# A change to a kernel

A Trainium2 kernel in raw Bass. Each change is traced through the code before it is run; then its result is given, and at the end why.

## The inputs

From the reference program:

~~~python
kernel_name = 'mk_conv_attn_hybrid_d2_conv_nchw768_r4_b6fe8a'
~~~

The reference program's inputs, by name, type and shape:

~~~text
x: float32 [4, 192, 16, 16]
L0_conv_w1: float32 [2, 8, 24, 24]
L0_conv_b1: float32 [2, 8, 24]
L0_conv_w2: float32 [2, 8, 24, 24]
L0_conv_b2: float32 [2, 8, 24]
L1_attn_w_qkv: float32 [192, 576]
L1_attn_b_qkv: float32 [576]
L1_attn_w_proj: float32 [192, 192]
L1_attn_b_proj: float32 [192]
L1_ffn_w_gate: float32 [192, 16]
L1_ffn_expert_bias: float32 [16]
L1_ffn_wg: float32 [16, 192, 384]
L1_ffn_wu: float32 [16, 192, 384]
L1_ffn_wd: float32 [16, 384, 192]
L1_ffn_swg: float32 [192, 384]
L1_ffn_swu: float32 [192, 384]
L1_ffn_swd: float32 [384, 192]
~~~

## The kernel

This version passes the check below. Parts that the changes do not touch are left out, as marked.

~~~python
from contextlib import ExitStack
import numpy as np
import concourse.bass as bass
from concourse import mybir
F32 = mybir.dt.float32
BF16 = mybir.dt.bfloat16
F16 = mybir.dt.float16
F32R = mybir.dt.float32r
I32 = mybir.dt.int32
U32 = mybir.dt.uint32
ALU = mybir.AluOpType
ACT = mybir.ActivationFunctionType
AX = mybir.AxisListType
B, C, H, W = 4, 192, 16, 16
N = H * W
TOK = B * N
# ... lines 17 to 27 left out
HEADS, HD = 12, 16
QUAD = 4
QUADS = HEADS // QUAD
# ... lines 31 to 33 left out
SCALE = HD ** -0.5
# ... lines 35 to 47 left out
MAIN = 37856
LATE = 3
BEFORE = 3
SPECTRAL = 2 * 2 * 768 + 3 * N + 4 * C + 3 * B * C + GROUPS * 2 * GC + 2 * GROUPS * B * MODES + B * (2 * C + IM - GC) + GROUPS * 129 + 4 * MODES
# ... lines 52 to 72 left out
def constants():
# ... lines 74 to 77 left out
    forward = np.concatenate([np.cos(angle), -np.sin(angle)], 1) / np.sqrt(N)
    twice = np.where((k2.ravel() == 0) | (k2.ravel() == W // 2), 1.0, 2.0)[:, None]
    real, imag = twice * np.cos(angle).T / np.sqrt(N), -twice * np.sin(angle).T / np.sqrt(N)
    order = np.arange(N).reshape(N // 4, 4).T.ravel()
    inverse = np.zeros((128, 3, N))
# ... lines 83 to 94 left out
    before = (p[:, None] < p[None, :]) * 1.0
# ... lines 96 to 100 left out
F_IDENT = F_INV + 3 * N
# ... lines 102 to 106 left out
def program(nc, a, out):
    ctx = ExitStack()
    with ctx:
        def sb(name, shape, dt=F32):
            return ctx.enter_context(nc.sbuf_tensor(name, shape, dt))
        def sem(name):
            return ctx.enter_context(nc.semaphore(name))
# ... lines 114 to 123 left out
        before, ones, upto = cb[:, 0:128], cb[:, 128:256], cb[0:E, 256:256 + E]
# ... lines 125 to 130 left out
        v_bias = sb("v_bias", [128, QUADS])[:, :]
        tok = sb("tok", [128, NT, C])
        tok_b = sb("tok_b", [128, NT, C])
        main = sb("main", [128, MAIN])
        at = [0]
        def carve(cols, start=None):
            at[0] = (at[0] if start is None else start) + cols
            assert at[0] <= MAIN, at[0]
            return main[:, at[0] - cols:at[0]]
        img = carve(2 * 768, E * GU - SPECTRAL).rearrange("p (q f) -> p q f", q=2)
        x_res = carve(2 * 768).rearrange("p (q f) -> p q f", q=2)
        inv = carve(3 * N).rearrange("p (k n) -> p k n", k=3)
# ... lines 143 to 146 left out
        assert at[0] <= (E - LATE) * GU
# ... lines 148 to 153 left out
        assert at[0] == E * GU
        wgate = sb("wgate", [128, 3, E])
        carve(0, E * GU + 4 * (GU + DN) + 4 * TILE - 40 * N)
        assert at[0] >= (E - LATE) * GU
        qk_sb = carve(2 * QUADS * 2 * N).rearrange("p (s m n) -> p s m n", s=2 * QUADS, m=2)
        q_shifted = carve(QUADS * N).rearrange("p (s n) -> p s n", s=QUADS)
        negmax = carve(QUADS * 2 * 128).rearrange("p (s q f) -> p s q f", s=QUADS, q=2)
        v_sb = carve(2 * 2 * HEADS * 32).rearrange("p (s k h d) -> p s k h d", s=2, k=2, h=HEADS)
        probs_flat = carve(2 * 8 * N)
        x_base = at[0]
        assert x_base == E * GU + 4 * (GU + DN) + 4 * TILE
        xT = carve(B * 2 * N).rearrange("p (b k n) -> p b k n", b=B, k=2)
# ... lines 166 to 169 left out
        after_xT = at[0]
        probs = probs_flat.rearrange("p (s h k n) -> p s h k n", s=2, h=QUAD, k=2)
        o_sb = carve(2 * 3 * N).rearrange("p (s j n) -> p s j n", s=2, j=3)
        after_o = at[0]
        by_query = carve(N)
        recip = carve(N // 32)
        v_bias_rows = o_sb[:, 0].rearrange("p j n -> p (j n)")[:, 0:QUADS * 128].rearrange("p (j n) -> p j n", j=QUADS)
        den = carve(N)
        stats = carve(NT * 6).rearrange("p (t s) -> p t s", t=NT)
        meanvar = carve(NT * 2).rearrange("p (t s) -> p t s", t=NT)
        std = carve(NT)
        rstd = carve(NT)
        eps_col = sb("eps_col", [128, 1])[:, :]
        warm = sb("warm", [128, 1])[:, :]
        warm_silu = sb("warm_silu", [128, 1])[:, :]
        ended_act = sb("ended_act", [128, 1])[:, :]
# ... lines 186 to 197 stand in the diff
        assert at[0] <= after_o
        is_part = carve(NT * TOPK * 64, after_o).bitcast(F16).rearrange("p (s q) -> p s q", s=NT * TOPK)
        assert at[0] <= xhat_start
        dense = carve(2 * 2 * N, after_xhat).rearrange("p (s m n) -> p s m n", s=2, m=2)
        silu_s = [carve(512, after_xhat), carve(512)]
        weight = carve(NT * TOPK).rearrange("p (t k) -> p t k", t=NT)
        slot_token = carve(32).bitcast(I32)
        slot_pair = carve(32).bitcast(U32)
        expert_i = carve(64).bitcast(I32)
        used_i = carve(2).bitcast(I32)
        tile_used = carve(32)
# ... lines 209 to 216 left out
        temporary = at[0]
# ... lines 218 to 231 left out
        assert at[0] <= MAIN - 4 * C
        xg = carve(2 * C, x_base + B * 2 * N).rearrange("p (s c) -> p s c", s=2)
# ... lines 234 to 236 left out
        assert at[0] <= after_xT
# ... lines 238 to 241 left out
        assert at[0] <= x_base
        y_back = carve(NT * TOPK * C, 0).rearrange("p (t k c) -> p t k c", t=NT, k=TOPK)
        out_T = carve(B * 2 * N).rearrange("p (b k n) -> p b k n", b=B, k=2)
        def read_back(queue, t):
            queue.dma_start(y_back[:, t].rearrange("p k c -> p (k c)"),
                            pair_rows[TOPK * TILE * t:TOPK * TILE * (t + 1), :].rearrange("(p k) c -> p (k c)", k=TOPK)).then_inc(back[t], 16)
        gu_e = lambda e: main[:, bass.ds(e * GU, GU)]
        dn_e = lambda e: down_all[:, bass.ds(e * DN, DN)]
        grid = ctx.enter_context(nc.psum_tensor("grid", [128, QUAD, 512], F32))
        bank = [grid[:, i, :] for i in range(QUAD)] + [ctx.enter_context(nc.psum_tensor(f"bank{i}", [128, 512], F32)) for i in range(QUAD, 8)]
        names = """ld_fwd ld_const ld_w1 ld_w2 ld_res ld_attn ld_qkv ld_shared ld_gu ld_dn
        zeroed w_zeroed w_spread filled eps_set negated
        spec_done spec_act spec_dve hid_done hid_ready y_done y_clipped y_ready img_done img_ready
        tok_done tok_ready tok_b_ready stats_ready mv_ready std_ready rstd_ready xhat_ready
        xT_done xT_ready v_bias_ready v_bias_done out_bias_ready first_done first_ready odd_rows_set dense_done dense_ready v_done v_ready smax_done smax_ready rT_done shift_ready
        st_done exp_ready pv_done by_query_ready recip_ready den_ready norm_ready proj_done attn_ready
        stats2 mv2 refined std2 rstd2 xhat2_ready xhat2_last xhat2_stored x2T_done x2T_ready
        logits_done gap_ready other_ready route member_ready tables_ready rank_done count_done base_done end_done inv_done
        padded_ready ended_ready is_part_ready id_tile_ready experts_done expert_ready used_ready loop_act loop_dve pair_ready slot_pair_ready scattered slot_token_ready
        sg_done su_done silu_s_ready hid_s_ready shared_done shared_ready
        xg_done xgT_ready w_gu_ready w_gu_first w_dn_ready gate_up_done silu_ready hidden_ready hT_done hT_ready down_done y_out_ready
        mixed half_mixed outT_done outT_ready stored""".split()
        S = {n: sem(n) for n in names}
        ld_pix = [sem(f"ld_pix{b}") for b in range(B)]
# ... lines 266 to 271 stand in the diff
            with engine.Fori(1, SURE // 2) as i:
                step(2 * i, 0, i)
                step(2 * i + 1, 1, i)
            step(SURE, 0, SURE // 2)
            used = engine.value_load(used_i[0:1, 0:1], min_val=SURE, max_val=TILES)
            with engine.Fori(SURE // 2, PAIRS - 1) as i:
                with engine.If(used > 2 * i + 1):
                    step(2 * i + 1, 1, i)
                    step(2 * i + 2, 0, i + 1)
            with engine.If(used > TILES - 2):
                for t in range(TILES - 2, TILES):
                    step(t, t % 2, t // 2)
# ... lines 284 to 294 left out
        def out_bank(b):
            return bank[6 if b == B - 1 else 7]
        def max_bank(n, h):
            return bank[h if n == 0 else RING[(2 * n + h - 2) % 3]]
        def score_banks(n):
            i = 2 if n == SPAN - 2 else 0
            return slice(i, i + 2)
        def dense_quads(p):
            return [m for m in (2 * p + 1, 2 * p + 2) if m < B * QUADS]
        def dense_bank(p, form):
            if p == 0:
                return bank[(5, 6)[form]][:, 0:N]
            return bank[6][:, N:2 * N] if form else bank[7][:, 0:N]
# ... lines 308 to 311 left out
        def dense_copies(p):
            quads = dense_quads(p)
            slot = quads[0] % (2 * QUADS)
            together = [slice(0, 2)] if len(quads) == 2 and slot + 1 < 2 * QUADS else [slice(f, f + 1) for f in range(len(quads))]
            return [(forms, part) for forms in together for part in range(2)]
        def value_bank(b, h):
            if b == 0:
                return bank[RING[h]][:, 0:C]
            return bank[6][:, N:N + C] if h else bank[7][:, 0:C]
# ... lines 321 to 328 left out
        def load_blocks(queue, dst, src, sem):
            for k in range(2):
                i, o = slice(BLK * k, BLK * k + BLK), slice(BLK * k, BLK * k + BLK)
                im = slice(IM + BLK * k, IM + BLK * k + BLK)
                block_k = src.rearrange("r (q k) i o -> k r i q o", k=2)[k]
                for r in range(2):
                    queue.dma_start(dst[i, :, r, o], block_k[r]).then_inc(sem, 16)
                    queue.dma_start(dst[im, :, 1 - r, o], block_k[r]).then_inc(sem, 16)
        @block.sync
        def _(sp):
# ... lines 339 to 346 left out
            sp.dma_start(cb[:, :], a["tables_bf16"]).then_inc(S["ld_attn"], 16)
            sp.dma_start(x_res, a["x"].rearrange("b c h w -> (b c h w)")
                         .rearrange("(q p f) -> p q f", q=2, p=128)).then_inc(S["ld_res"], 16)
            for rows, m, start in ((slice(0, 128), 0, 0), (slice(0, 128), 1, C - 128), (slice(64, 128), 2, 128), (slice(0, 64), 2, 0)):
                for part in range(2):
                    sp.dma_start(w_d[rows, m, :, part, :], a["w_qkv"][start:start + rows.stop - rows.start, part * C:(part + 1) * C]
                                 .rearrange("p (j n) -> p j n", j=QUADS)).then_inc(S["ld_qkv"], 16)
            sp.dma_start(w_v[:, 0, :], a["w_qkv"][0:128, 2 * C:3 * C]).then_inc(S["ld_qkv"], 16)
            sp.dma_start(w_v[:, 1, :], a["w_qkv"][C - 128:C, 2 * C:3 * C]).then_inc(S["ld_qkv"], 16)
            sp.dma_start(w_v[64:128, 2, :], a["w_qkv"][128:C, 2 * C:3 * C]).then_inc(S["ld_qkv"], 16)
            sp.dma_start(w_v[0:64, 2, :], a["w_qkv"][0:C - 128, 2 * C:3 * C]).then_inc(S["ld_qkv"], 16)
            sp.wait_ge(S["w_zeroed"], 6)
            with nc.allow_non_contiguous_dma(reason="a bias per row"):
                for part in range(2):
# ... lines 361 to 372 stand in the diff
            sp.dma_start(wgate[:, 2, :], a["expert_bias"].partition_broadcast(128)).then_inc(S["ld_attn"], 16)
            sp.dma_start(shared_gu[:, 0:FF], a["swg"][0:128, :]).then_inc(S["ld_shared"], 16)
            sp.dma_start(shared_gu[:, FF:2 * FF], a["swu"][C - 128:C, :]).then_inc(S["ld_shared"], 16)
            sp.dma_start(shared_gu[64:128, 2 * FF:], a["swg"][128:C, :]).then_inc(S["ld_shared"], 16)
            sp.dma_start(shared_gu[0:64, 2 * FF:], a["swu"][0:C - 128, :]).then_inc(S["ld_shared"], 16)
            sp.dma_start(shared_dn[:, :].rearrange("p (k c) -> p k c", k=FC),
                         a["swd"].rearrange("(k p) c -> p k c", k=FC)).then_inc(S["ld_shared"], 16)
            gu_all = main[:, 0:E * GU].rearrange("p (e g) -> p e g", g=GU)
            def load_gate_up(start, end):
                for cols, rows, src, source_rows in ((slice(0, FF), slice(0, 128), "wg", slice(0, 128)),
                                                     (slice(FF, 2 * FF), slice(0, 128), "wu", slice(C - 128, C)),
                                                     (slice(2 * FF, GU), slice(64, 128), "wg", slice(128, C)),
                                                     (slice(2 * FF, GU), slice(0, 64), "wu", slice(0, C - 128))):
                    sp.dma_start(gu_all[rows, start:end, cols],
                                 a[src][start:end, source_rows, :].rearrange("e p f -> p e f")).then_inc(S["ld_gu"], 16)
            def load_down(start, end):
                sp.dma_start(down_all[:, start * DN:end * DN].rearrange("p (x c) -> p x c", c=C),
                             a["wd"][start:end].rearrange("e f c -> (e f) c").rearrange("(x p) c -> p x c", p=128)).then_inc(S["ld_dn"], 16)
            def spread_rows(p):
                if p == 0:
                    sp.wait_ge(S["odd_rows_set"], 2)
                for forms, part in dense_copies(p):
                    last = dense_quads(p)[forms.stop - 1]
                    slot = last % (2 * QUADS) + 1
                    sp.wait_ge(S["dense_ready"], 2 * p + forms.stop)
                    if last >= 2 * QUADS:
# ... lines 399 to 404 stand in the diff
            sp.wait_ge(S["tok_ready"], B)
            load_down(*DN_GROUPS[1])
# ... lines 407 to 420 stand in the diff
            for t in range(0, NT, 2):
                read_back(sp, t)
            for b in range(B):
                sp.wait_ge(S["outT_ready"], b + 1)
                sp.dma_start(out[b].rearrange("(k p) h w -> p k (h w)", k=2), out_T[0:CH, b]).then_inc(S["stored"], 16)
            sp.wait_ge(S["stored"], 16 * B)
        @block.gpsimd
        def _(pool):
            nc.gpsimd.memset(w1, 0.0).then_inc(S["zeroed"], 1)
            nc.gpsimd.memset(b1, 0.0).then_inc(S["zeroed"], 1)
            nc.gpsimd.memset(w2, 0.0).then_inc(S["zeroed"], 1)
            nc.gpsimd.memset(pix[:, :, 2 * C:], 0.0).then_inc(S["zeroed"], 1)
            pool.wait_ge(S["zeroed"], 4)
            nc.gpsimd.memset(b1[32:IM, :], 1.0).then_inc(S["zeroed"], 1)
            pool.wait_ge(S["zeroed"], 5)
            nc.gpsimd.memset(first_bias[:, 0:1], 0.0).then_inc(S["w_zeroed"], 1)
            nc.gpsimd.memset(first_bias[:, 1:2], 1.0).then_inc(S["w_zeroed"], 1)
            nc.gpsimd.memset(v_bias, 0.0).then_inc(S["w_zeroed"], 1)
            nc.gpsimd.memset(wgate[:, 1, :], 0.0).then_inc(S["w_zeroed"], 1)
            nc.gpsimd.memset(wproj, 0.0).then_inc(S["w_zeroed"], 1)
            nc.gpsimd.memset(w_first, 0.0).then_inc(S["w_zeroed"], 1)
            nc.gpsimd.memset(negmax, 0.0).then_inc(S["filled"], 1)
            nc.gpsimd.memset(v_sb, 1.0).then_inc(S["filled"], 1)
            pool.wait_ge(S["hid_ready"], 2 * GROUPS)
            for part in range(2):
# ... lines 446 to 452 stand in the diff
            nc.gpsimd.tensor_scalar(iota_h, iota, -1.0, None, ALU.mult).then_inc(S["tables_ready"], 1)
            nc.gpsimd.tensor_scalar(first_slot_h, iota[:, 0:32], float(TILE), None, ALU.mult).then_inc(S["tables_ready"], 1)
            nc.gpsimd.tensor_copy(pair_id_h, pair_id).then_inc(S["tables_ready"], 1)
            def store_rows(t):
                pool.dma_start(xhat_rows[128 * t:128 * t + 128, :], xhat2[:, t, :]).then_inc(S["xhat2_stored"], 16)
            refined = [0]
            def refine(instruction):
                refined[0] += 1
                instruction.then_inc(S["refined"], 1)
                pool.wait_ge(S["refined"], refined[0])
            for b in range(B - 1):
                tiles = slice(2 * b, 2 * b + 2)
# ... lines 465 to 523 left out
        def _(act):
# ... lines 525 to 531 left out
            for b in range(B):
                act.wait_ge(S["spec_done"], 2 * b + 1)
                act.activation(spec[:, 0:2, b * MODES:(b + 1) * MODES],
                               bank[2 * b][:, 0:2 * MODES].rearrange("p (q m) -> p q m", q=2), ACT.Copy).then_inc(S["spec_act"], 1)
# ... lines 536 to 541 left out
            act.wait_ge(S["eps_set"], 1)
            act.activation(warm, eps_col, ACT.Sqrt)
            def token_major(s):
                pair, h = s // 2, s % 2
                act.wait_ge(S["tok_done"], s + 1)
                dst = tok[:, 4 * pair + h:4 * pair + h + 3:2, :].rearrange("p b (g i) -> p b g i", i=3)
                src = bank[s][:, 0:3 * 128].rearrange("p (i b g) -> p b g i", i=3, b=2)
                act.activation(dst, src, ACT.Copy).then_inc(S["tok_ready"], 1)
            def deviations(tiles, mv, std_sem):
                act.wait_ge(S[mv], tiles.stop)
                act.activation(std[:, tiles.start:tiles.stop], meanvar[:, tiles.start:tiles.stop, 1], ACT.Sqrt, bias=eps_col).then_inc(S[std_sem], 1)
            def xT_rows(b):
# ... lines 554 to 560 stand in the diff
            def dense_rows(p):
                act.wait_ge(S["dense_done"], p + 1)
                if p >= 2:
                    wait_spread(act, dense_quads(p - 2)[0])
                for form, m in enumerate(dense_quads(p)):
                    j = m % QUADS
                    act.activation(dense[:, p % 2, form, :], dense_bank(p, form), ACT.Identity, bias=dense_bias[:, j:j + 1]).then_inc(S["dense_ready"], 1)
            def values(b):
                if b == 0:
                    act.wait_ge(S["filled"], FILL_SET)
                act.wait_ge(S["v_done"], b + 1)
# ... lines 572 to 578 stand in the diff
            def shared_silu(u):
                act.wait_ge(S["sg_done"], u + 1)
                if u >= 2:
                    act.wait_ge(S["hid_s_ready"], u - 1)
                act.activation(silu_s[u % 2], bank[shared_banks(u)[0]][:, :], ACT.Silu).then_inc(S["silu_s_ready"], 1)
            for s in range(2):
                token_major(s)
            deviations(HALVES[0], "mv_ready", "std_ready")
            for b in range(2):
                xT_rows(b)
            for s in range(2, 4):
                token_major(s)
# ... lines 591 to 596 left out
            for n in range(SPAN):
                b, u, quad = n // UNITS, n % UNITS, n // 2
                act.wait_ge(S["st_done"], n + 1)
                if quad >= 2:
                    act.wait_ge(S["pv_done"], quad - 1)
                act.activation(probs[:, quad % 2, 2 * (n % 2):2 * (n % 2) + 2, :, :].rearrange("p h k n -> p h (k n)"), grid[:, score_banks(n), :], ACT.Exp, scale=SCALE).then_inc(S["exp_ready"], 1)
# ... lines 603 to 621 left out
            def columns(t, p):
# ... lines 623 to 625 left out
                act.activation(xgT[:, p], bank[5][:, 0:256].rearrange("p (k n) -> p k n", k=2), ACT.Copy).then_inc(S["xgT_ready"], 1)
            def expert(t, h):
                return act.value_load(expert_i[0:1, bass.ds(2 * t + h, 1)], min_val=0, max_val=E - 1)
            def down_weights(t, p):
                if not (isinstance(t, int) and t < 2):
                    act.wait_ge(S["down_done"], t - 1)
                for h in range(2):
                    act.activation(w_dn[:, p, h, :], dn_e(expert(t, h)), ACT.Copy).then_inc(S["w_dn_ready"], 1)
# ... lines 634 to 638 left out
            def hidden_columns(t):
# ... lines 640 to 642 left out
                act.activation(hiddenT, bank[4][:, 0:FF], ACT.Copy).then_inc(S["hT_ready"], 1)
# ... lines 644 to 654 left out
            act.wait_ge(S["pv_done"], 3 * B)
            act.wait_ge(S["expert_ready"], 1)
            act.activation(w_gu[:, 0, 1, :], gu_e(expert(0, 1)), ACT.Copy).then_inc(S["w_gu_first"], 1)
# ... lines 658 to 666 left out
            act.activation(ended_act, eps_col, ACT.Copy).then_inc(S["loop_act"], 1)
# ... lines 668 to 673 left out
            for b in range(B):
                act.wait_ge(S["outT_done"], b + 1)
                act.activation(out_T[0:CH, b, :, :], bank[b][0:CH, :].rearrange("p (k n) -> p k n", k=2), ACT.Copy).then_inc(S["outT_ready"], 1)
        @block.vector
        def _(dve):
            vec = nc.vector
            vec.memset(eps_col, EPS).then_inc(S["eps_set"], 1)
            for b in range(B):
                dve.wait_ge(S["spec_done"], 2 * b + 2)
                vec.tensor_copy(spec[:, 2:4, b * MODES:(b + 1) * MODES],
                                bank[2 * b + 1][:, 0:2 * MODES].rearrange("p (q m) -> p q m", q=2)).then_inc(S["spec_dve"], 1)
                if b == 1:
                    for w, loaded, count in ((w1, "ld_w1", 10), (w2, "ld_w2", 9)):
                        dve.wait_ge(S[loaded], 16 * count)
                        vec.tensor_scalar(w[IM:, :, 0, :], w[IM:, :, 0, :], -1.0, None, ALU.mult).then_inc(S["negated"], 1)
            for u, (v, dst) in enumerate(spectrum_units()):
                dve.wait_ge(S["y_done"], u + 1)
                c = clipped[0:v.shape[0], u % 2]
# ... lines 692 to 698 stand in the diff
                                w_d[rows, m, 0, part, :]).then_inc(S["w_spread"], 1)
            vec.tensor_copy(v_bias_rows, v_bias.unsqueeze(2).broadcast_to([128, QUADS, 128])).then_inc(S["v_bias_ready"], 1)
            dve.wait_ge(S["ld_res"], 16)
            def add_input(z):
                pair, jj = z // 2, z % 2
                dve.wait_ge(S["img_done"], z + 1)
                vec.tensor_tensor(img[:, pair, 384 * jj:384 * jj + 384], bank[4 + z][:, 0:384],
                                  x_res[:, pair, 384 * jj:384 * jj + 384], ALU.add).then_inc(S["img_ready"], 1)
            def statistics(tiles, sem_stats, sem_mv, ready):
                for t in tiles:
                    ready(t)
                    vec.bn_stats(stats[:, t, :], tok[:, t, :]).then_inc(S[sem_stats], 1)
# ... lines 711 to 713 left out
            def normal(tiles, dst, part, sem_std, sem_rstd, sem_out):
                dve.wait_ge(S[sem_std], part + 1)
                vec.reciprocal(rstd[:, tiles.start:tiles.stop], std[:, tiles.start:tiles.stop]).then_inc(S[sem_rstd], 1)
# ... lines 717 to 730 left out
            def shift_queries(g):
                dve.wait_ge(S["rT_done"], g + 1)
                if g >= QUADS:
                    dve.wait_ge(S["st_done"], 2 * (g - QUADS) + 2)
                vec.tensor_tensor(q_shifted[:, g % QUADS], bank[5][:, 0:N], qk_sb[:, g % (2 * QUADS), 0], ALU.add).then_inc(S["shift_ready"], 1)
# ... lines 736 to 745 left out
            def top_two(part):
                tiles = LOGIT_PARTS[part]
                sl = slice(tiles.start, tiles.stop)
# ... lines 749 to 752 left out
                for t in tiles:
                    dve.wait_ge(S["route"], steps[0] - len(tiles) + 1)
                    put(vec.max_index(top_i[:, t, :], top[:, t, :], logits[:, t, :]))
                dve.wait_ge(S["route"], steps[0])
                step(vec.tensor_copy(top_f[:, sl], top_i[:, sl, 0:TOPK]))
                step(vec.tensor_tensor(chosen[:, sl], iota[:, 0:E].unsqueeze(1).unsqueeze(1).broadcast_to([128, len(tiles), TOPK, E]),
                                       top_f[:, sl].unsqueeze(3).broadcast_to([128, len(tiles), TOPK, E]), ALU.is_equal))
                vec.tensor_tensor(member[:, sl], chosen[:, sl, 0, :], chosen[:, sl, 1, :], ALU.add).then_inc(S["member_ready"], 1)
            def normalise(quad):
                b, j = quad // QUADS, quad % QUADS
                pv = attend_bank(quad)[:, 0:N]
# ... lines 764 to 770 stand in the diff
                if b >= 2 and j == 0:
                    dve.wait_ge(S["proj_done"], b - 1)
                vec.tensor_tensor(o_sb[:, b % 2, j], pv, den, ALU.mult).then_inc(S["norm_ready"], 1)
            def add_attention(b):
                dve.wait_ge(S["proj_done"], b + 1)
                if b == 0:
                    dve.wait_ge(S["tok_b_ready"], 1)
                vec.tensor_tensor(tok[:, 2 * b:2 * b + 2, :], tok_b[:, 2 * b:2 * b + 2, :],
                                  out_bank(b)[:, 0:2 * C].rearrange("p (h c) -> p h c", h=2), ALU.add).then_inc(S["attn_ready"], 1)
            def statistics_of(b):
                statistics(range(2 * b, 2 * b + 2), "stats2", "mv2", lambda t: dve.wait_ge(S["attn_ready"], t // 2 + 1))
            for z in range(3):
                add_input(z)
            for half in range(2):
                statistics(HALVES[half], "stats_ready", "mv_ready", lambda t: dve.wait_ge(S["tok_ready"], 2 * (t // 4) + t % 2 + 1))
                normal(HALVES[half], xhat, half, "std_ready", "rstd_ready", "xhat_ready")
# ... lines 787 to 793 stand in the diff
            shift_queries(0)
            maxima(2)
            for n in range(SPAN):
                b, u = n // UNITS, n % UNITS
                out = [c for c in range(B - 1) if OUT_AT[c] + 1 == n]
                for c in out:
                    add_attention(c)
                    if c == B - 2:
                        statistics_of(c)
                if n % 2 and n + 1 < SPAN:
                    shift_queries((n + 1) // 2)
                if n + LEAD < SPAN:
# ... lines 806 to 902 left out
            step(vec.reciprocal(weight[:, :, 0], small[:, 2, :]))
# ... lines 904 to 931 left out
        def _(pe):
            mm, tr = nc.tensor.matmul, nc.tensor.transpose
            pe.wait_ge(S["ld_fwd"], 16)
            pe.wait_ge(S["zeroed"], 4)
            for u in range(2 * B):
# ... lines 937 to 939 left out
                for q in range(2):
                    for k in range(2):
                        col = k * C + (2 * (u % 2) + q) * GC
                        for r in range(2):
                            last = mm(bank[u][IM * r:IM * r + IM, q * MODES:(q + 1) * MODES], pix[:, b, col:col + IM],
# ... lines 945 to 947 left out
            for v in range(2 * GROUPS):
# ... lines 949 to 955 left out
                mm(bank[4 + v % 4][:, 0:2 * MODES], w1[:, q, :, :], spec[:, q, bp * 2 * MODES:(bp + 1) * 2 * MODES],
# ... lines 957 to 960 left out
            for u, (dst, _) in enumerate(spectrum_units()):
# ... lines 962 to 965 left out
                for q in range(GROUPS):
                    if k < 2:
                        m = (2 * pair + k) * MODES
                        last = mm(dst[:, 2 * q * GC:2 * (q + 1) * GC], hid[:, q, m:m + MA], w2[:, q, :, :], start=True, stop=True)
                    else:
                        for bb in range(2):
                            m = (2 * pair + bb) * MODES + MA
                            for r in range(2):
                                last = mm(dst[IM * r:IM * r + MB, bb * C + q * GC:bb * C + (q + 1) * GC], hid[:, q, m:m + MB],
# ... lines 975 to 977 left out
            def inverse(z):
# ... lines 979 to 982 left out
                for j in range(2):
                    for k in range(3):
                        for bb in range(2):
                            b, rows = 2 * pair + bb, slice(0, 128 if k == 1 else MA)
                            y = y_high[:, b, :] if k == 1 else y_low[0:MA, b, :, k // 2, :]
                            last = mm(bank[4 + z][64 * bb:64 * bb + 64, j * C:(j + 1) * C], inv[rows, k, (2 * jj + j) * 64:(2 * jj + j) * 64 + 64],
# ... lines 989 to 1009 left out
            def project_first():
# ... lines 1011 to 1013 left out
                dst = (bank[4][:, 0:N], bank[7][:, 0:N])
                for part in range(2):
                    mm(dst[part], w_first[:, part, :], xT[:, 0, part, :], start=True, stop=False)
                for part in range(2):
                    rows = slice(64 - 64 * part, 128 - 64 * part)
                    last = mm(dst[part], w_first[rows, 2, :], xT[rows, 0, 1 - part, :], start=False, stop=True)
                last.then_inc(S["first_done"], 1)
            values_made, dense_made, rows_made, attended = [0], [0], [0], [0]
            def wait_evicted():
                if values_made[0]:
                    pe.wait_ge(S["v_ready"], 2 * values_made[0])
                if dense_made[0]:
                    pe.wait_ge(S["dense_ready"], dense_made[0])
            def project_pair(p):
# ... lines 1028 to 1034 left out
                if p == 5:
                    pe.wait_ge(S["attn_ready"], 1)
                for form, m in enumerate(quads):
                    if form and attended[0]:
                        pe.wait_ge(S["norm_ready"], attended[0])
                    mm(dense_bank(p, form), w_d[:, form, m % QUADS].rearrange("p s n -> p (s n)"), xT[:, m // QUADS, form, :], start=True, stop=False)
                for form, m in enumerate(quads):
                    rows = slice(64 - 64 * form, 128 - 64 * form)
                    last = mm(dense_bank(p, form), w_d[rows, 2, m % QUADS].rearrange("p s n -> p (s n)"), xT[rows, m // QUADS, 1 - form, :], start=False, stop=True)
                last.then_inc(S["dense_done"], 1)
                dense_made[0] += len(quads)
            def project_v(b):
# ... lines 1047 to 1049 left out
                else:
                    wait_evicted()
                if b >= 2:
                    pe.wait_ge(S["attn_ready"], b - 1)
                for h in range(2):
                    if h and attended[0]:
                        pe.wait_ge(S["norm_ready"], attended[0])
                    mm(value_bank(b, h), xT[:, b, h, 128 * h:128 * h + 128], w_v[:, h, :], start=True, stop=False)
                for h in range(2):
                    rows = slice(64 - 64 * h, 128 - 64 * h)
                    last = mm(value_bank(b, h), xT[rows, b, 1 - h, 128 * h:128 * h + 128], w_v[rows, 2, :], start=False, stop=True)
                last.then_inc(S["v_done"], 1)
# ... lines 1062 to 1068 stand in the diff
            def pair_for_max(n, qh):
                g, pair = n // 2, n % 2
                if qh == 0:
                    if g == 0:
                        pe.wait_ge(S["first_ready"], 2)
                    else:
                        wait_spread(pe, g)
                    if n < 2:
                        pe.wait_ge(S["tok_ready"], 2 * n + 2)
                    if n == 1:
                        pe.wait_ge(S["v_ready"], 2)
                for h in range(2):
                    if qh == 0 and 2 * n + h >= 5:
                        pe.wait_ge(S["smax_ready"], 2 * n + h - 2)
                    rows = slice(64 * pair + 32 * h, 64 * pair + 32 * h + 32)
                    last = mm(max_bank(n, h)[:, qh * N:qh * N + N], qk_sb[rows, g % (2 * QUADS), 0, 128 * qh:128 * qh + 128],
# ... lines 1085 to 1098 left out
            def pair_scores(n, kh):
                g, pair = n // 2, n % 2
                if kh == 0:
# ... lines 1102 to 1104 left out
                    elif n == SPAN - 1:
                        pe.wait_ge(S["exp_ready"], n - 1)
                    elif n:
                        pe.wait_ge(S["exp_ready"], n)
                for h in range(2):
                    rows = slice(64 * pair + 32 * h, 64 * pair + 32 * h + 32)
                    last = mm(grid[:, score_banks(n).start + h, kh * N:kh * N + N], qk_sb[rows, g % (2 * QUADS), 1, 128 * kh:128 * kh + 128],
                              q_shifted[rows, g % QUADS, :], start=True, stop=True)
                if kh == 1:
                    last.then_inc(S["st_done"], 1)
            def attend(quad):
                b, j, s = quad // QUADS, quad % QUADS, quad % 2
                pe.wait_ge(S["exp_ready"], 2 * quad + 2)
                wait_evicted()
                attended[0] += 1
                if j == 0:
                    pe.wait_ge(S["v_ready"], 2 * b + 2)
                if quad == B * QUADS - 1:
                    pe.wait_ge(S["attn_ready"], B - 1)
                elif quad:
                    pe.wait_ge(S["norm_ready"], quad)
                for kh in range(2):
                    for h in range(QUAD):
                        last = mm(attend_bank(quad)[32 * h:32 * h + 32, 0:N], v_sb[:, b % 2, kh, QUAD * j + h, :], probs[:, s, h, kh, :],
                                  start=(kh == 0), stop=(kh == 1))
                last.then_inc(S["pv_done"], 1)
            def project_out(b, quads=range(QUADS)):
# ... lines 1132 to 1143 stand in the diff
                                  start=(h == 0 and j == 0), stop=(j == QUADS - 1), skip_group_check=True)
                if QUADS - 1 in quads:
                    last.then_inc(S["proj_done"], 1)
            def tokens_for_experts(b):
                if b == B - 1:
                    pe.wait_ge(S["xhat2_last"], 2)
                    pe.wait_ge(S["x2T_ready"], b)
                else:
                    pe.wait_ge(S["xhat2_ready"], 2 * b + 2)
                if b < 2:
                    wait_evicted()
                    pe.wait_ge(S["attn_ready"], 2 * b + 1)
# ... lines 1156 to 1161 left out
            def gate_logits(part):
# ... lines 1163 to 1172 left out
                else:
                    pe.wait_ge(S["norm_ready"], B * QUADS)
                mm(dst[:, tiles.start:tiles.stop, :], ident, wgate[:, 2, :].unsqueeze(1).broadcast_to([128, len(tiles), E]),
                   start=True, stop=False, skip_group_check=True)
                for t in tiles:
                    for k in range(2):
                        last = mm(dst[:, t, :], x2T[:, t // 2, k, 128 * (t % 2):128 * (t % 2) + 128], wgate[:, k, :],
                                  start=False, stop=(k == 1), skip_group_check=True)
# ... lines 1181 to 1230 left out
            def shared_gate_up(u, images=range(2), phases=range(2)):
                half, f = u // FC, u % FC
                cols = slice(N * images.start, N * images.stop)
                batch = slice(2 * half + images.start, 2 * half + images.stop)
                if 0 in phases:
                    for m in range(2):
                        mm(bank[shared_banks(u)[m]][:, cols], shared_gu[:, m * FF + 128 * f:m * FF + 128 * f + 128],
                           x2T[:, batch, m, :], start=True, stop=False)
                if 1 in phases:
                    for m in range(2):
                        rows = slice(64 - 64 * m, 128 - 64 * m)
                        last = mm(bank[shared_banks(u)[m]][:, cols], shared_gu[rows, 2 * FF + 128 * f:2 * FF + 128 * f + 128],
# ... lines 1243 to 1245 left out
            def shared_down(u, parts=range(FC)):
                for f in parts:
                    for h in range(2):
                        t = 2 * u + h
                        last = mm(shared_down_bank(u)[:, h * C:(h + 1) * C], hid_s[:, f, 128 * (t % 4):128 * (t % 4) + 128],
                                  shared_dn[:, f * C:(f + 1) * C], start=(f == 0 and h == 0), stop=(f == FC - 1), skip_group_check=True)
                if parts.stop == FC:
                    last.then_inc(S["shared_done"], 1)
            def rank_and_count():
                pe.wait_ge(S["member_ready"], len(LOGIT_PARTS))
                rank = bank[5][:, 0:NT * E].rearrange("p (t e) -> p t e", t=NT)
                for t in range(NT):
                    last = mm(bank[4][0:E, 256:384], member[:, t, :], ones, start=(t == 0), stop=(t == NT - 1))
                last.then_inc(S["count_done"], 1)
                mm(rank, before, member, start=True, stop=False, skip_group_check=True)
                for t in range(NT - 1):
                    mm(rank[:, t + 1:, :], ones, member[:, t:t + 1, :].broadcast_to([128, NT - 1 - t, E]),
                       start=False, stop=False, skip_group_check=True)
            def base():
                pe.wait_ge(S["padded_ready"], 1)
                rank = bank[5][:, 0:NT * E].rearrange("p (t e) -> p t e", t=NT)
                mm(rank, padded[0:E, :], before[0:E, 0:E].unsqueeze(1).broadcast_to([E, NT, E]), start=False, stop=True,
                   skip_group_check=True).then_inc(S["base_done"], 1)
                mm(bank[4][0:E, 384:448], upto, padded[0:E, 0:64], start=True, stop=True).then_inc(S["end_done"], 1)
            def slot_tokens():
                pe.wait_ge(S["is_part_ready"], 1)
                pe.wait_ge(S["id_tile_ready"], 1)
                for s in range(NT * TOPK):
                    last = mm(bank[5][:, 128:160], is_part[:, s, :], id_tile[:, s, :], start=(s == 0), stop=(s == NT * TOPK - 1))
                last.then_inc(S["inv_done"], 1)
            def tile_experts():
# ... lines 1277 to 1283 stand in the diff
            project_out(B - 1, range(0, 2))
            project_out(B - 1, range(2, 3))
            shared_gate_up(0, first)
            gate_logits(2)
            tokens_for_experts(3)
            gate_logits(3)
            shared_gate_up(0, second, range(0, 1))
            rank_and_count()
            shared_gate_up(0, second, range(1, 2))
            base()
            shared_gate_up(1)
            pe.wait_ge(S["attn_ready"], B)
# ... lines 1296 to 1313 left out
            def gate_up_low(t, p):
# ... lines 1315 to 1323 left out
                for m in range(2):
                    for h in range(2):
                        mm(bank[2 * m + p][HALF * h:HALF * h + HALF, 0:FF], xgT[:, p, m, HALF * h:HALF * h + HALF],
                           w_gu[:, p, h, m * FF:(m + 1) * FF], start=True, stop=False)
            def gate_up_tail(p):
                for m in range(2):
                    rows = slice(64 - 64 * m, 128 - 64 * m)
                    for h in range(2):
                        last = mm(bank[2 * m + p][HALF * h:HALF * h + HALF, 0:FF], xgT[rows, p, 1 - m, HALF * h:HALF * h + HALF],
# ... lines 1333 to 1341 left out
            def down(t, p):
# ... lines 1343 to 1346 left out
                for f in range(FC):
                    for h in range(2):
                        last = mm(bank[6][HALF * h:HALF * h + HALF, 0:C], hiddenT[:, 128 * f + HALF * h:128 * f + HALF * h + HALF],
# ... lines 1350 to 1393 left out
_NAMES = {"x": "x", "w1": "L0_conv_w1", "b1": "L0_conv_b1", "w2": "L0_conv_w2", "b2": "L0_conv_b2",
          "w_qkv": "L1_attn_w_qkv", "b_qkv": "L1_attn_b_qkv", "w_proj": "L1_attn_w_proj", "b_proj": "L1_attn_b_proj",
# ... lines 1396 to 1403 left out
    arrays.update(tables_f32=tables[0], tables_bf16=tables[1])
# ... lines 1405 to 1408 left out
~~~

## The check

Each version is built for the chip and then run in the instruction-level simulator with its race detector on. The run must end, and the outputs must be finite and agree with the reference within bounds. A version can fail by a data race, a semaphore race, a deadlock, NaN or inf, wrong values, a read of memory that it has not written, or a refusal by the build. The simulator fills memory that was never written with NaN and refuses most reads of bytes that still belong to an earlier tile.

## Change 1, to the kernel above

~~~diff
--- before.py
+++ after.py
@@ -186,12 +186,15 @@
         ended_dve = sb("ended_dve", [128, 1])[:, :]
         w_first = carve(3 * 128).rearrange("p (m n) -> p m n", m=3)
         carve(192)
+        o_rows = carve(2 * N, at[0] - 576).rearrange("p (s n) -> p s n", s=2)
+        carve(64)
         xhat_start = at[0]
         xhat = carve(NT * C).rearrange("p (t c) -> p t c", t=NT)
         after_xhat = at[0]
         carve(0, MAIN - 4 * C)
         wproj = carve(3 * C).rearrange("p (j n) -> p j n", j=3)
         bproj = carve(C)
+        wproj_rows = carve(C, MAIN - 5 * C)
         x2T = carve(B * 2 * N, x_base).rearrange("p (b k n) -> p b k n", b=B, k=2)
         xhat2 = xhat
         hid_s = carve(FC * 512, after_xT).rearrange("p (f n) -> p f n", f=FC)
@@ -266,6 +269,7 @@
         gathered = [sem(f"gathered{p}") for p in range(2)]
         y_stored = [sem(f"y_stored{p}") for p in range(2)]
         back = [sem(f"back{i}") for i in range(NT)]
+        o_moved = [sem(f"o_moved{i}") for i in range(2)]
         spread_qk = [sem(f"spread_qk{i}") for i in range(2)]
         block = ctx.enter_context(nc.Block())
         def loop_pairs(engine, step):
@@ -361,12 +365,9 @@
                     sp.dma_start(first_bias[0:128:2, part:part + 1], a["b_qkv"][part * C:part * C + 64].unsqueeze(1)).then_inc(S["ld_qkv"], 16)
                     sp.dma_start(dense_bias[64 * part:64 * part + 64, :],
                                  a["b_qkv"][part * C:(part + 1) * C].rearrange("(j r) -> r j", j=QUADS)).then_inc(S["ld_qkv"], 16)
-                for r in range(4):
-                    sp.dma_start(v_bias[32 * r:32 * r + HD, :],
-                                 a["b_qkv"][2 * C:3 * C].rearrange("(j r d) -> r d j", r=4, d=HD)[r]).then_inc(S["ld_qkv"], 16)
-            for r in range(4):
-                sp.dma_start(wproj[32 * r:32 * r + HD, :, :],
-                             a["w_proj"].rearrange("(j r d) n -> r d j n", r=4, d=HD)[r]).then_inc(S["ld_attn"], 16)
+                sp.dma_start(v_bias[0:128:2, :], a["b_qkv"][2 * C:3 * C].rearrange("(j r) -> r j", j=QUADS)).then_inc(S["ld_qkv"], 16)
+            sp.dma_start(wproj[0:128:2, :, :], a["w_proj"].rearrange("(j r) n -> r j n", j=QUADS)).then_inc(S["ld_attn"], 16)
+            sp.dma_start(wproj_rows, a["w_proj"][0:128, :]).then_inc(S["ld_attn"], 16)
             sp.dma_start(bproj[:, :], a["b_proj"].partition_broadcast(128)).then_inc(S["ld_attn"], 16)
             sp.dma_start(wgate[:, 0, :], a["w_gate"][0:128, :]).then_inc(S["ld_attn"], 16)
             sp.dma_start(wgate[64:128, 1, :], a["w_gate"][128:C, :]).then_inc(S["ld_attn"], 16)
@@ -399,6 +400,11 @@
                         sp.wait_ge(S["st_done"], 2 * (last - 2 * QUADS) + 2)
                     sp.dma_start(qk_sb[0:128:2, slot - (forms.stop - forms.start):slot, part, :],
                                  dense[64 * part:64 * part + 64, p % 2, forms, :]).then_inc(spread_qk[p % 2], 16)
+            def move_attended(b, j):
+                sp.wait_ge(S["norm_ready"], QUADS * b + j + 1)
+                if b >= 2:
+                    sp.wait_ge(S["proj_done"], b - 1)
+                sp.dma_start(o_rows[64 * j:64 * j + 64, b % 2, :], o_sb[0:128:2, b % 2, j, :]).then_inc(o_moved[b % 2], 16)
             load_gate_up(*GU_GROUPS[0])
             load_down(*DN_GROUPS[0])
             spread_rows(0)
@@ -407,14 +413,20 @@
             spread_rows(1)
             spread_rows(2)
             load_gate_up(*GU_GROUPS[1])
+            move_attended(0, 0)
             spread_rows(3)
             load_gate_up(*GU_GROUPS[2])
+            move_attended(0, 1)
             spread_rows(4)
             load_gate_up(*GU_GROUPS[3])
+            move_attended(1, 0)
             load_down(*DN_GROUPS[2])
+            move_attended(1, 1)
             spread_rows(5)
             load_gate_up(*GU_GROUPS[4])
             load_down(*DN_GROUPS[3])
+            for j in range(2):
+                move_attended(2, j)
             sp.wait_ge(S["st_done"], UNITS * B)
             load_gate_up(*GU_GROUPS[5])
             sp.wait_ge(S["scattered"], 1)
@@ -446,7 +458,7 @@
                 nc.gpsimd.memset(qk_sb[:, 1:, part, :], float(part)).then_inc(S["odd_rows_set"], 1)
             pool.wait_ge(S["out_bias_ready"], 1)
             pool.wait_ge(S["tok_ready"], B)
-            pool.wait_ge(S["ld_attn"], 9 * 16)
+            pool.wait_ge(S["ld_attn"], 7 * 16)
             nc.gpsimd.tensor_tensor(tok_b[:, :, :], tok[:, :, :],
                                     bproj_all[:, :].unsqueeze(1).broadcast_to([128, NT, C]), ALU.add).then_inc(S["tok_b_ready"], 1)
             pool.wait_ge(S["ld_const"], 2 * 16)
@@ -554,7 +566,7 @@
                 act.wait_ge(S["xT_done"], b + 1)
                 act.activation(xT[:, b, :, :], bank[4 + b][:, :].rearrange("p (k n) -> p k n", k=2), ACT.Copy).then_inc(S["xT_ready"], 1)
             def first_queries_keys():
-                act.wait_ge(S["ld_qkv"], 16 * 20)
+                act.wait_ge(S["ld_qkv"], 16 * 17)
                 act.wait_ge(S["first_done"], 1)
                 for part, src in enumerate((bank[4], bank[7])):
                     act.activation(qk_sb[:, 0, part], src[:, 0:N], ACT.Identity, bias=first_bias[:, part:part + 1]).then_inc(S["first_ready"], 1)
@@ -572,7 +584,7 @@
                 if b >= 2:
                     act.wait_ge(S["pv_done"], QUADS * (b - 1))
                 for h in range(2):
-                    act.activation(v_sb[:, b % 2, h, :, 0:HD], value_bank(b, h).rearrange("p (h d) -> p h d", d=HD), ACT.Copy).then_inc(S["v_ready"], 1)
+                    act.activation(v_sb[:, b % 2, h, :, 0::2], value_bank(b, h).rearrange("p (h d) -> p h d", d=HD), ACT.Copy).then_inc(S["v_ready"], 1)
             def tokens_for_experts(b):
                 act.wait_ge(S["x2T_done"], b + 1)
                 act.activation(x2T[:, b, :, :], x2T_bank(b)[:, :].rearrange("p (k n) -> p k n", k=2), ACT.Copy).then_inc(S["x2T_ready"], 1)
@@ -692,7 +704,7 @@
                 vec.tensor_scalar(c, v, LAMBDA, -LAMBDA, ALU.min, ALU.max).then_inc(S["y_clipped"], 1)
                 dve.wait_ge(S["y_clipped"], u + 1)
                 vec.tensor_tensor(dst, v, c, ALU.subtract).then_inc(S["y_ready"], 1)
-            dve.wait_ge(S["ld_qkv"], 16 * 20)
+            dve.wait_ge(S["ld_qkv"], 16 * 17)
             dve.wait_ge(S["w_zeroed"], 6)
             for rows, m, part in ((slice(0, 128), 0, 0), (slice(0, 128), 1, 1), (slice(64, 128), 2, 0), (slice(0, 64), 2, 1)):
                 vec.tensor_copy(w_first[rows, m, :].rearrange("p (x t) -> p x t", t=2)[:, :, 0],
@@ -764,7 +776,7 @@
                 dve.wait_ge(S["pv_done"], quad + 1)
                 vec.transpose(by_query, pv).then_inc(S["by_query_ready"], 1)
                 dve.wait_ge(S["by_query_ready"], quad + 1)
-                vec.reciprocal(recip, by_query[:, HD::32]).then_inc(S["recip_ready"], 1)
+                vec.reciprocal(recip, by_query[:, 1::32]).then_inc(S["recip_ready"], 1)
                 dve.wait_ge(S["recip_ready"], quad + 1)
                 vec.transpose(den, recip.unsqueeze(2).broadcast_to([128, N // 32, 32])).then_inc(S["den_ready"], 1)
                 dve.wait_ge(S["den_ready"], quad + 1)
@@ -787,7 +799,7 @@
                 if half == 0:
                     add_input(3)
                     dve.wait_ge(S["v_bias_done"], 1)
-                    dve.wait_ge(S["ld_attn"], 9 * 16)
+                    dve.wait_ge(S["ld_attn"], 7 * 16)
                     vec.tensor_tensor(bproj_all[:, :], bank[3][:, 0:C], bproj, ALU.add).then_inc(S["out_bias_ready"], 1)
             for n in range(2):
                 maxima(n)
@@ -1062,7 +1074,7 @@
                 values_made[0] += 1
             def out_bias():
                 pe.wait_ge(S["v_bias_ready"], 1)
-                pe.wait_ge(S["ld_attn"], 9 * 16)
+                pe.wait_ge(S["ld_attn"], 7 * 16)
                 for j in range(QUADS):
                     last = mm(bank[3][:, 0:C], v_bias_rows[:, j, :], wproj[:, j, :], start=(j == 0), stop=(j == QUADS - 1))
                 last.then_inc(S["v_bias_done"], 1)
@@ -1132,12 +1144,22 @@
                 pe.wait_ge(S["norm_ready"], QUADS * b + quads.stop)
                 if 0 in quads:
                     if b == 0:
-                        pe.wait_ge(S["ld_attn"], 9 * 16)
+                        pe.wait_ge(S["ld_attn"], 7 * 16)
                     else:
                         pe.wait_ge(S["attn_ready"], b)
                     if b >= 1:
                         pe.wait_ge(S["x2T_ready"], 2 if b == B - 1 else 1)
                     wait_evicted()
+                if b < B - 1:
+                    pe.wait_ge(o_moved[b % 2], 2 * 16 * (b // 2 + 1))
+                    for h in range(2):
+                        cols = slice(128 * h, 128 * h + 128)
+                        mm(out_bank(b)[:, h * C:(h + 1) * C], o_rows[:, b % 2, cols], wproj_rows,
+                           start=(h == 0), stop=False, skip_group_check=True)
+                        last = mm(out_bank(b)[:, h * C:(h + 1) * C], o_sb[:, b % 2, QUADS - 1, cols], wproj[:, QUADS - 1, :],
+                                  start=False, stop=True, skip_group_check=True)
+                    last.then_inc(S["proj_done"], 1)
+                    return
                 for h in range(2):
                     for j in quads:
                         last = mm(out_bank(b)[:, h * C:(h + 1) * C], o_sb[:, b % 2, j, 128 * h:128 * h + 128], wproj[:, j, :],
@@ -1277,7 +1299,7 @@
                 pe.wait_ge(S["ended_ready"], 1)
                 mm(bank[4][0:1, 448:512], ones[0:E, 0:1], ended[0:E, :], start=True, stop=True).then_inc(S["experts_done"], 1)
             pe.wait_ge(S["ld_shared"], 5 * 16)
-            pe.wait_ge(S["ld_attn"], 9 * 16)
+            pe.wait_ge(S["ld_attn"], 7 * 16)
             first, second = range(0, 1), range(1, 2)
             attend(3 * B - 1)
             tokens_for_experts(2)
~~~

### Trace

1. Hunks in order.
   - Carving: `o_rows` (512 columns) is laid over `w_first` and the first 128 of the 192 columns after it; `wproj_rows` is at MAIN-5C.
   - New semaphores `o_moved[0..1]`.
   - SP loads: v_bias takes one DMA, wproj takes one with even partitions, and `wproj_rows` is added.
   - `move_attended` is defined and called six times.
   - `ld_attn` waits go from 9 to 7 and `ld_qkv` waits from 20 to 17.
   - Values go to even columns `0::2` of v_sb; the denominator is read at `1::32`.
   - `project_out` for b<3 uses `o_rows`/`wproj_rows` plus quad 2 from o_sb.

2. Load counts. For `ld_qkv`: w_d 4*2=8, w_v 4, first_bias and dense_bias 2*2=4, v_bias 1, total 17. For `ld_attn`: cb, wproj, wproj_rows, bproj, two gate slices, expert_bias, total 7. Every printed wait uses the full count, as the Trainium skill's DMA page demands for landed data.

3. Layout. Is the head order kept? PV puts head h, dim d at partition 32h+2d. `a["w_proj"].rearrange("(j r) n -> r j n", j=QUADS)` has r=16h+d, stored at partition 2r=32h+2d. These match. v_bias uses the same r. Odd rows of wproj and v_bias hold zeros, since SP waits `S["w_zeroed"], 6` before both loads.

4. Denominator. v_sb is memset to 1.0 and only even columns are rewritten, so column 1 of each head is ones. PV row 32h+1 is the sum; after the 32x32 transpose it sits at column 1 of each block. `by_query[:, 1::32]` gives 8 elements, matching recip's N//32. Odd o_sb rows become about 1, finite, and meet zero weights. The activation output and input are both [128,12,16].

5. Compact rows. `o_rows[64*j:64*j+64]` receives o_sb's even partitions, so row 64j+16h+d equals w_proj row 64j+r, and `wproj_rows` holds rows 0..127. Source and destination are [64,256] F32. The partition step of two is in dim 0 of a DMA, where the DGE takes the partition. The matmul operands use 128 contiguous partitions.

6. PSUM flags. For h=0 the first mm has start=True, which clears the bank's bits; the second adds. For h=1 the first mm has start=False and meets clear bits in columns C:2C, so it overwrites, then the next adds. Per the Trainium skill's PSUM page that is right. The output is 384 columns, within one bank.

7. `o_rows` bytes. w_first takes 384, pad 192; `at[0] - 576` is w_first's start; 512+64 restores the same xhat_start. Could the first move hit w_first while it is read? `move_attended(0, 0)` waits norm_ready 1, which follows pv_done 1, issued on PE after project_first; PE matmuls complete in order. is_part (1024 from after_o) also overlaps: o_rows begins at after_o+600 (256+8+256+48+16+8+8). Its producer line is not printed. It feeds slot_tokens; routing needs all member tiles, whose inputs follow attn_ready 3 and hence proj_done 3.

8. Slot reuse. Can o_sb be rewritten under a DMA that reads it? normalise for b>=2, j=0 waits `S["proj_done"], b - 1`; project_out(b-2) had waited for `o_moved`, so both reads are done. Can o_rows slot 0 be rewritten early? move(2,j) waits proj_done 1. Can an early increment help the threshold 32 in project_out(0)? The third DMA on `o_moved[0]` is issued only after proj_done 1, so 32 means the first two. The next threshold is 64 with four DMAs. Slot 1 has two in total, threshold 32.

9. Deadlock question: SP now blocks in order.
   - project_out(0) needs move(0,1), which stands behind spread_rows(3): dense_ready 8 and st_done 6. project_out(0) already waits norm_ready 3, so st_done 6 holds. Is project_pair(3) earlier on PE? Pairs from p=1 use bank 7, which is also out_bank(0), and only `if p == 5` waits attn_ready 1; bank safety therefore puts pairs 3 and 4 before project_out(0). The loop with OUT_AT is left out, so this order is inferred.
   - project_out(1) needs moves (1,0) and (1,1), behind spread_rows(4): dense_ready 10, st_done 10; it already has norm 6, so st_done 12.
   - project_out(2) needs spread_rows(5): dense_ready 11, st_done 12. Pair 5 waits only attn_ready 1, and out_bank(1) is bank 7 too, so it precedes project_out(1).
   - In the other direction, spread_rows(3) waits norm 1 while quad 7 is first needed at n=14; spread_rows(4) waits norm 2, needed at n=18; spread_rows(5) waits norm 5, needed at n=22. q_shifted and negmax have three quad slots, so maxima cannot run far ahead. The circle stays open.

10. `wproj_rows` space. It occupies 36896..37088. The left-out temporaries are guarded only by `assert at[0] <= MAIN - 4 * C`, i.e. 37088, so an overlap would not be refused. The printed regions after after_xhat are dense and silu_s (1024 either way) and small routing arrays. Their total cannot be formed because lines 209-231 are missing. wproj_rows is dead after project_out(2), so only a temporary written before then could hurt. No printed line shows one.

11. Late reuse. hid_s lies over o_sb and is filled from shared_gate_up(0, first), issued after project_out(3); the moves' reads finished before project_out(2). Image 3 keeps the direct o_sb path with the same even-row wproj.

12. Weighing: counts, layout, flags and slot reuse all close. The riskiest new access is the SP move into o_rows, closed by the wait on norm_ready, the proj_done wait and the full `o_moved` thresholds. Residual risks are unseen temporaries over wproj_rows (a race) and the unseen PE order (a deadlock). The forecast is a pass.

Verdict before the run: it passes the check (chance of passing: 74 in 100).

### Result

The version passed the check.

## Why change 1 passed

A near version failed with a semaphore race:

~~~text
SemaphoreRace: SP (I-153) increments semaphore 157:o_moved from 32 to 48 and is not ordered after PE (I-2922)'s wait for it >= 32, which can be met by SP (I-129) (incremented it to 16), SP (I-141) (incremented it to 32) and also by SP (I-141) (incremented it to 32) and this update: on hardware the wait may pass after either.
~~~

From that version to this one:

~~~diff
--- before.py
+++ after.py
@@ -258,5 +258,5 @@
         tok_done tok_ready tok_b_ready stats_ready mv_ready std_ready rstd_ready xhat_ready
         xT_done xT_ready v_bias_ready v_bias_done out_bias_ready first_done first_ready odd_rows_set dense_done dense_ready v_done v_ready smax_done smax_ready rT_done shift_ready
-        st_done exp_ready pv_done by_query_ready recip_ready den_ready norm_ready o_moved proj_done attn_ready
+        st_done exp_ready pv_done by_query_ready recip_ready den_ready norm_ready proj_done attn_ready
         stats2 mv2 refined std2 rstd2 xhat2_ready xhat2_last xhat2_stored x2T_done x2T_ready
         logits_done gap_ready other_ready route member_ready tables_ready rank_done count_done base_done end_done inv_done
@@ -270,4 +270,5 @@
         y_stored = [sem(f"y_stored{p}") for p in range(2)]
         back = [sem(f"back{i}") for i in range(NT)]
+        o_moved = [sem(f"o_moved{i}") for i in range(2)]
         spread_qk = [sem(f"spread_qk{i}") for i in range(2)]
         block = ctx.enter_context(nc.Block())
@@ -404,5 +405,5 @@
                 if b >= 2:
                     sp.wait_ge(S["proj_done"], b - 1)
-                sp.dma_start(o_rows[64 * j:64 * j + 64, b % 2, :], o_sb[0:128:2, b % 2, j, :]).then_inc(S["o_moved"], 16)
+                sp.dma_start(o_rows[64 * j:64 * j + 64, b % 2, :], o_sb[0:128:2, b % 2, j, :]).then_inc(o_moved[b % 2], 16)
             load_gate_up(*GU_GROUPS[0])
             load_down(*DN_GROUPS[0])
@@ -1151,5 +1152,5 @@
                     wait_evicted()
                 if b < B - 1:
-                    pe.wait_ge(S["o_moved"], 2 * 16 * (b + 1))
+                    pe.wait_ge(o_moved[b % 2], 2 * 16 * (b // 2 + 1))
                     for h in range(2):
                         cols = slice(128 * h, 128 * h + 128)
~~~

The easiest place to break was the count that tells PE that a pair of moves into `o_rows` has landed. Each of images 0 to 2 makes two DMAs of 16. In the near version all six raised one `o_moved`, and PE waited `2 * 16 * (b + 1)`. The message shows it: SP I-129 and I-141 bring the semaphore to 32, SP I-153 takes it to 48, and nothing orders I-153 after PE's wait for 32 or after the increments that the wait counts. By the order of SP's calls the third move is `move_attended(1, 0)`, whose own wait is only for `norm_ready` and not for PE's wait. On the chip its engines' early increments could fill the count while an earlier move is still landing; the Trainium skill's DMA page describes this for two DMAs sharing one semaphore and asks for one per in-flight slot.

The passing version raises `o_moved[b % 2]`. Slot 0 next rises for image 2, whose move first runs `sp.wait_ge(S["proj_done"], b - 1)`, that is 1. PE raises `proj_done` after its wait for 32 in `project_out(0)`, so the third increment of slot 0 is ordered behind that wait. Slot 1 gets only two DMAs and one wait for 32. The rule comes from the message and that page.

The trace in hindsight. Step 8 decided it: it asked whether an early increment could help the threshold 32 and closed it with `proj_done` 1. Step 7's number stands: "o_rows begins at after_o+600 (256+8+256+48+16+8+8)". TOK is 1024; with 128-token tiles NT is 8, so the terms are right, and all carved columns between `after_o` and `w_first` are printed. Step 9 inferred PE's order from bank use, and steps 7 and 10 rested on left-out producers and temporaries. The pass settles the simulator's side of these: no deadlock, no race over `wproj_rows` or `is_part`.

To carry over. When DMAs that refill alternating buffers raise a semaphore, check that each DMA of the next buffer raises it only after the consumer's wait on the current one, or after the increments which that wait counts; use a semaphore per slot, with the refill ordered behind that wait.
